# A change to a kernel

A Trainium2 kernel in raw Bass. Each change is traced through the code before it is run; then its result is given, and at the end why.

## The inputs

From the reference program:

~~~python
kernel_name = 'mk_gnn_preln_d4_gnn_r16_3c1c4b'
~~~

The reference program's inputs, by name, type and shape:

~~~text
x: float32 [3125, 128]
src: int32 [100000]
dst: int32 [100000]
edge_type_16: int32 [100000]
edge_weight: float32 [100000]
L0_gnn_W1: float32 [128, 128]
L0_gnn_a_src1: float32 [4, 32]
L0_gnn_a_dst1: float32 [4, 32]
L0_gnn_b1: float32 [128]
L0_gnn_W2: float32 [128, 128]
L0_gnn_a_src2: float32 [4, 32]
L0_gnn_a_dst2: float32 [4, 32]
L0_gnn_b2: float32 [128]
L1_gnn_weights: float32 [4, 128, 128]
L2_gnn_Wself1: float32 [128, 128]
L2_gnn_Wneigh1: float32 [128, 128]
L2_gnn_b1: float32 [128]
L2_gnn_Wself2: float32 [128, 128]
L2_gnn_Wneigh2: float32 [128, 128]
L2_gnn_b2: float32 [128]
L2_gnn_Wself3: float32 [128, 128]
L2_gnn_Wneigh3: float32 [128, 128]
L2_gnn_b3: float32 [128]
L2_gnn_Wskip1: float32 [128, 128]
L2_gnn_Wskip2: float32 [128, 128]
L2_gnn_g1: float32 [128]
L2_gnn_beta1: float32 [128]
L2_gnn_g2: float32 [128]
L2_gnn_beta2: float32 [128]
L2_gnn_g3: float32 [128]
L2_gnn_beta3: float32 [128]
L2_gnn_a1: float32 []
L2_gnn_a2: float32 []
L2_gnn_a3: float32 []
L3_gnn_edge_emb_W: float32 [16, 32]
L3_gnn_msg_W: float32 [128, 160]
L3_gnn_msg_b: float32 [128]
L3_gnn_upd_W: float32 [128, 128]
L3_gnn_upd_b: float32 [128]
L3_gnn_ln_g: float32 [128]
L3_gnn_ln_b: float32 [128]
~~~

## The kernel

This version passes the check below. Parts that the changes do not touch are left out, as marked.

~~~python
from contextlib import ExitStack
import concourse.bass as bass
from concourse import mybir
F32 = mybir.dt.float32
BF16 = mybir.dt.bfloat16
I32 = mybir.dt.int32
ALU = mybir.AluOpType
ACT = mybir.ActivationFunctionType
AX = mybir.AxisListType
N = 3125
D = 128
E = 100000
HEADS = 4
HC = D // HEADS
TYPES = 16
TP = 128
NT = 25
CH = 7
CW = 448
NP = CH * CW
TL = NP - (NT - 1) * TP
XL = N - (NT - 1) * TP
TS = N // NT
EC = 784
# ... lines 25 to 31 stand in the diff
class Order:
    def __init__(self, eng, sem):
        self.eng, self.sem, self.n, self.off = eng, sem, 0, 0
# ... lines 35 to 38 left out
    def add(self, ins):
# ... lines 40 to 43 left out
def sweep(eng, n, body):
    def at(t):
# ... lines 46 to 53 left out
def steps(eng, g, body, order=None, ordered=0, slots=2):
    turns = EC // g // slots
    for i in range(slots):
        body(i, i, i < 2)
    start = order.n if order else 0
    with eng.Fori(1, turns) as i:
        for u in range(slots):
            if order:
                order.off = (i - 1) * (slots * ordered)
            body(i * slots + u, u, False)
    if order:
        assert order.n == start + slots * ordered
        order.n, order.off = start + slots * ordered * (turns - 1), 0
def group(i, g):
    return slice(g * i, g * i + g) if isinstance(i, int) else bass.ds(i * g, g)
class EdgeSteps:
    def __init__(self, g, areas, dt, upto, ones, loaded, rows, eq_done, summed, targets, copied, added):
        self.g, self.upto, self.ones = g, upto, ones
        self.loaded, self.rows, self.eq_done, self.summed = loaded, rows, eq_done, summed
        self.targets, self.copied, self.added = targets, copied, added
        n, d = g * g * TP, g * TP
        size = n + 2 * d
        self.words = size if dt == F32 else (size + 1) // 2
        self.eq, self.diagonal, self.eqd = [], [], []
        for a in areas:
            a = a[:, 0:self.words] if dt == F32 else a[:, 0:self.words].bitcast(dt)
            self.eq.append(a[:, 0:n].rearrange("p (b n) -> p b n", b=g))
            self.diagonal.append(a[:, 0:n + d].rearrange("p (b n) -> p b n", b=g)[:, :, 0:TP])
            self.eqd.append(a[:, n + d:n + 2 * d].rearrange("p (b n) -> p b n", b=g))
def graph_layers(nc, x, src, dst, etype, eweight, W1, as1, ad1, b1, W2, as2, ad2, b2, LW,
# ... lines 84 to 86 left out
    with ExitStack() as ctx:
        def sb(name, shape, dt=F32):
            return ctx.enter_context(nc.sbuf_tensor(name, shape, dt))
        sems = {}
        def S(name):
            if name not in sems:
                sems[name] = ctx.enter_context(nc.semaphore(name))
            return sems[name]
        count_d = nc.dram_tensor("edge_count", [NP * NP + JUNK, 1], F32).ap()
# ... lines 96 to 103 stand in the diff
        X, Dinv, H, Sf, Df, P0, P1, P2, P3 = (arr(k) for k in range(9))
        seg = fm[0:TP, 5 * NP:9 * NP].rearrange("p (h n) -> p h n", h=HEADS)
        tiles = sb("tiles", [128, 3 * NP])
        A = [tiles[0:TP, s * NP:(s + 1) * NP] for s in range(3)]
        NM = sb("node_major", [TP, NT, D])
        hs = sb("stationary_tile", [TP, 3, D])
        edges = sb("edges", [TP, 3, EC], I32)
        srcI, dstI, typeI = (edges[:, k, :] for k in range(3))
# ... lines 112 to 121 left out
        def col(name):
            if name not in col_at:
                col_at[name] = len(col_at)
                assert len(col_at) <= 64
            return cols[:, col_at[name]:col_at[name] + 1]
        s8 = sb("s8", [TP, NT * HEADS])
        s2 = sb("s2", [TP, NT * HEADS])
        s1 = sb("s1", [TP, NT * HEADS])
# ... lines 130 to 137 stand in the diff
              for s in range(3)]
        smaxD = tiles[0:TP, 0:NT * D]
        accs = tiles[:, 8256:8256 + 2 * CW].rearrange("p (g n) -> p g n", g=2)
# ... lines 141 to 147 stand in the diff
        upto_b = sb("upto_b", [TP, TP], BF16)
        ones_b = sb("ones_b", [TP, 2], BF16)
# ... lines 150 to 159 stand in the diff
        jk = sb("junk_step", [TP, 2, GB])
# ... lines 161 to 176 stand in the diff
        SIN = [H, Df, Sf]
        NM_ATT, NM_V, NM_S, NM_MSG, NM_LAST = [1, 2], [3, 4, 5], [6, 7, 8], 9, 10
        SEG_ALL = [HEADS * NT * (k + 1) + 3 * HEADS for k in range(2)]
        BIG = ctx.enter_context(nc.psum_tensor("BIG", [128, CH, 512], F32))
# ... lines 181 to 186 stand in the diff
        ROWS = [(k, h) for k in range(2) for h in range(HEADS)]
        ROWS_AT = {0: ROWS[0:2], 22: ROWS[2:5], 23: ROWS[5:8]}
        def ch(a):
# ... lines 190 to 204 left out
        for n, _ in loads:
            mat(n)
        asel, adel, selA, selB, denA, denB = (mat(n) for n in ("asel", "adel", "selA", "selB", "denA", "denB"))
        pick = sb("pick", [128, HEADS, TP])
        weT = sb("weT", [32, D])
        type_part = sb("type_part", [TYPES, D])
# ... lines 211 to 214 left out
        def _(sp):
            full = (NT - 1) * TP
            sp.dma_start(NM[:, 0:NT - 1, :], x[0:full, :].rearrange("(t p) n -> p t n", p=TP)).then_inc(S("x_loaded"), 16)
            sp.dma_start(NM[0:XL, NT - 1, :], x[full:, :]).then_inc(S("x_loaded"), 16)
            sp.wait_ge(S("zero_tile"), 1)
            for m, flat, sem in ((count_m, count_d, "count_cleared"), (weight_m, weight_d, "weight_cleared")):
                with sp.Fori(0, NT - 1) as t:
# ... lines 222 to 230 stand in the diff
                        sp.wait_ge(S("seg_step"), t * HEADS + (HEADS * NT * k + HEADS))
                    else:
                        sp.wait_ge(S("tile_free"), t + (NT * (k - 2) + 1))
                    n = rows_of(t)
                    sp.dma_start(A[s][0:n, :], matrix[bass.ds(t * TP, TP), :] if not isinstance(t, int)
                                 else matrix[t * TP:t * TP + n, :]).then_inc(S(f"tile_in{s}"), 16)
                sweep(sp, k, body)
            def attention(layer):
                for q in range(CH):
                    base = 25 * (CH * layer + q)
                    def body(t, s, turn):
                        sp.wait_ge(S("w_made"), t + (base + 1))
                        n = rows_of(t)
                        rows_t = bass.ds(t * TP, TP) if not isinstance(t, int) else slice(t * TP, t * TP + n)
# ... lines 245 to 251 stand in the diff
                if layer:
                    sp.wait_ge(S("attended"), 1 * CH)
                stream(count_m, k)
                k += 1
                sp.wait_ge(S("seg_step"), SEG_ALL[layer])
                attention(layer)
            sp.wait_ge(S("attended"), 2 * CH)
            sp.wait_ge(S("weights_added"), 16 * EC)
            for j in range(3):
                stream(weight_m, k)
                k += 1
# ... lines 263 to 275 stand in the diff
        @block.gpsimd
        def _(pool):
            o = Order(pool, S("pool_order"))
            o(nc.gpsimd.memset(A[0], 0.0))
            pool.nop().then_inc(S("zero_tile"), 1)
# ... lines 281 to 285 left out
            pool.nop().then_inc(S("pads_made"), 1)
# ... lines 287 to 297 left out
            o(nc.gpsimd.affine_select(out=ident, in_=ident, compare_op=ALU.not_equal, fill=1.0,
                                      base=0, pattern=[[-1, 128]], channel_multiplier=1))
            o(nc.gpsimd.affine_select(out=upto[:, :], in_=upto[:, :], compare_op=ALU.is_ge, fill=0.0, base=0,
                                      pattern=[[1, TP]], channel_multiplier=-1))
# ... lines 302 to 307 left out
            for g, (sel, den) in enumerate(((selA, denA), (selB, denB))):
                for e in range(2):
                    f = slice(64 * g + HC * e, 64 * g + HC * e + HC)
# ... lines 311 to 317 stand in the diff
                pool.wait_ge(S("edge_targets"), i + 1)
                pool.wait_ge(S("edge_sums"), i + 1)
                if not (first and s == 0):
                    pool.wait_ge(S("counts_added"), i * (16 * GB))
                pool.nop(nofuse=True)
                for a in range(GB):
                    nc.gpsimd.indirect_dma_start(
                        out=count_d, out_offset=bass.IndirectOffsetOnAxis(ap=idx[:, s, a:a + 1], axis=0),
                        in_=vs[:, s, a, 3:4], in_offset=None, bounds_check=NP * NP + JUNK - 1,
                        compute_op=ALU.add).then_inc(S("counts_added"), 16)
            steps(pool, GB, scatter)
            pool.wait_ge(S("counts_added"), 16 * EC)
            pool.nop().then_inc(S("count_done"), 1)
            pool.wait_ge(S("weight_cleared"), 16 * (NT + 1))
            def scatter_weights(i, s, first):
                o(nc.gpsimd.tensor_copy(wvs[:, s, :], wsum[:, group(i, GB)]))
                o(nc.gpsimd.tensor_copy(wis[:, s, :], widx[:, group(i, GB)]))
                if not (first and s == 0):
                    pool.wait_ge(S("weights_added"), i * (16 * GB))
                pool.nop(nofuse=True)
                for a in range(GB):
                    nc.gpsimd.indirect_dma_start(
                        out=weight_d, out_offset=bass.IndirectOffsetOnAxis(ap=wis[:, s, a:a + 1], axis=0),
# ... lines 341 to 378 stand in the diff
            pe.nop().then_inc(S("hp_free"), 3)
            def mm(out_ap, lhsT, rhs, start=True, stop=True):
                return nc.tensor.matmul(out_ap, lhsT, rhs, start=start, stop=stop)
            def product(terms, ready, done, by_chunk=None):
                for sem, v in ready:
                    pe.wait_ge(S(sem), v)
                for b in range(CH):
                    if by_chunk:
                        pe.wait_ge(S(by_chunk[0]), by_chunk[1] + b + 1)
                    for j, (w, a) in enumerate(terms):
                        last = mm(big[:, b, :], w, chunk(a, b), j == 0, j == len(terms) - 1)
                    last.then_inc(S(done), 1)
# ... lines 391 to 393 left out
            def to_node_major(a, ready, strided=False):
                for sem, v in ready:
                    pe.wait_ge(S(sem), v)
                for t in range(NT):
                    n = TS if strided else rows_of(t)
                    nodes = slice(t, N, NT) if strided else slice(t * TP, t * TP + n)
                    last = nc.tensor.transpose(bigT[0:n, t, :], a[:, nodes], ident)
                last.then_inc(S("turned"), 1)
            def to_feature_major(ready):
                for sem, v in ready:
                    pe.wait_ge(S(sem), v)
                for t in range(NT):
                    n = TP if t < NT - 1 else XL
                    last = nc.tensor.transpose(BIG[:, t // 4, (t % 4) * TP:(t % 4) * TP + n], NM[0:n, t, :], ident[0:n, 0:n])
                last.then_inc(S("fm_turned"), 1)
            def key_rows(i, s, e):
                pe.wait_ge(S(e.loaded), i + 1)
                for a in range(e.g):
                    last = nc.tensor.transpose(turned_keys[s][:, a, :],
                                               ks[:, s, a:a + 1].to_broadcast([TP, TP]), ident[0:TP, 0:TP])
                last.then_inc(S(e.rows), 1)
            def count_equal(i, s, first, e):
                pe.wait_ge(S(e.eq_done), i * (e.g + 1) + (e.g + 1))
                if not first:
                    pe.wait_ge(S(e.copied), i - 1)
                    pe.wait_ge(S(e.targets), i - 1)
                for a in range(e.g):
                    mm(counted[s][:, a:a + 1], e.eqd[s][:, a, :], e.ones)
            def sum_values(s, e, value, width):
                for a in range(e.g):
                    for b in range(a + 1):
                        last = mm(BIG[0:TP, 4 + s, a * width:(a + 1) * width], e.eq[s][:, b, a * TP:(a + 1) * TP],
                                  value(b), b == 0, b == a)
                last.then_inc(S(e.summed), 1)
            def edge_results_read(e):
                n = EC // e.g
                pe.wait_ge(S(e.targets), n)
                pe.wait_ge(S(e.copied), n)
                pe.wait_ge(S(e.eq_done), (e.g + 1) * (n + 1))
            def aggregate(j):
                k = 2 + j
                def body(t, s, turn):
                    pe.wait_ge(S(f"tile_in{s}"), (turn + 1) * 16)
                    pe.wait_ge(S("hs_ready"), t + (25 * j + 1))
                    first, stop = isinstance(t, int) and t == 0, isinstance(t, int) and t == NT - 1
                    n = rows_of(t)
                    for b in range(CH):
                        last = mm(big[:, b, :], hs[0:n, s, :], A[s][0:n, b * CW:(b + 1) * CW], first, stop)
# ... lines 442 to 445 left out
            for layer in range(2):
# ... lines 447 to 458 left out
                if layer == 0:
# ... lines 460 to 467 left out
                    def degree(t, s, turn):
                        pe.wait_ge(S(f"tile_in{s}"), (turn + 1) * 16)
                        first, stop = isinstance(t, int) and t == 0, isinstance(t, int) and t == NT - 1
                        n = rows_of(t)
                        for b in range(CH):
                            last = mm(big[:, b, :], ones_m[0:n, :], A[s][0:n, b * CW:(b + 1) * CW], first, stop)
# ... lines 474 to 478 left out
                for t in range(NT):
# ... lines 480 to 482 left out
                    for h in range(HEADS):
                        last = nc.tensor.transpose(BIG[0:n, t % CH, h * TP:(h + 1) * TP],
# ... lines 485 to 487 left out
                for t in range(NT):
                    n = rows_of(t)
                    last = nc.tensor.transpose(BIG[:, t // 4, (t % 4) * TP:(t % 4) * TP + n],
# ... lines 491 to 498 left out
                def place(q):
# ... lines 500 to 509 left out
                for q in range(CH):
                    base = 25 * (CH * layer + q)
                    def body(t, s, turn):
                        if isinstance(t, int) and q + 1 < CH:
                            make_rows(q + 1, ROWS_AT.get(t, []))
                        pe.wait_ge(S("hp_made"), t * 2 + (2 * base + 2))
                        pe.wait_ge(S("w_made"), t + (base + 4))
                        first, stop = isinstance(t, int) and t == 0, isinstance(t, int) and t == NT - 1
                        n = rows_of(t)
                        for h in range(HEADS):
                            g, e = h // 2, h % 2
                            last = mm(att_sum[q % 2][g], hp[s][0:n, g, e * 128:(e + 1) * 128], U[s][0:n, h, :],
                                      first and e == 0, stop and e == 1)
                        last.then_inc(S("hp_free"), 1)
# ... lines 524 to 529 left out
            nc.tensor.transpose(SM[:, 0:128], mat("msgx"), ident)
            nc.tensor.transpose(SM[:, 128:256], mat("updW"), ident)
            nc.tensor.transpose(SM[0:32, 256:384], msge[:, :], ident)
# ... lines 533 to 538 stand in the diff
            product([(mat(f"LW{k}"), V[k]) for k in range(4)], [("v_ready", 4)], "lanczos_out")
            layer_norm(2)
            pe.wait_ge(S("w_copied"), 1)
            mm(SM[0:TYPES, 0:D], embT[:, :], weT[:, :], True, False)
            mm(SM[0:TYPES, 0:D], ones_m[0:1, 0:TYPES], msgb_row[:, :], False, True).then_inc(S("types_made"), 1)
            for j in range(3):
# ... lines 545 to 549 left out
                product([(mat(f"Wself{j + 1}"), SIN[j]), (mat(f"Wneigh{j + 1}"), P0)], [], "sage_out",
                        ("sage_agg", CH * j))
                layer_norm(3 + j)
# ... lines 553 to 575 stand in the diff
        @block.scalar
        def _(act):
            o = Order(act, S("act_order"))
            A_ = nc.scalar.activation
            turned = [0]
            def copy_nm(others=0, strided=False):
# ... lines 582 to 588 left out
                act.nop().then_inc(S("nm_ready"), 1)
            def layer_norm(k):
                for b in range(CH):
                    act.wait_ge(S("ln_cen"), CH * k + b + 1)
                    A_(chunk(LN[k][3], b), chunk(LN[k][1], b), ACT.Square).then_inc(S("ln_square"), 1)
# ... lines 594 to 629 left out
            for layer in range(2):
# ... lines 631 to 636 left out
                if layer == 0:
                    act.wait_ge(S("keys_made"), 1)
                    def load_key(i, s):
                        A_(ks[:, s, :], keyF[:, group(i, GB)], ACT.Copy).then_inc(S("edge_keys"), 1)
# ... lines 641 to 688 left out
                for q in range(CH):
                    base = 25 * (CH * layer + q)
                    def body(t, s, turn):
# ... lines 692 to 697 left out
                        for h in range(HEADS):
# ... lines 699 to 701 left out
                            A_(U[s][0:n, h, :], U[s][0:n, h, :], ACT.Exp, bias=sc).then_inc(S("exp_made"), 1)
# ... lines 703 to 710 left out
                for q in range(CH):
                    A_(chunk(P3, q), chunk(P3, q), ACT.Exp, scale=-1.0).then_inc(S("att_inverse"), 1)
# ... lines 713 to 718 left out
            A_(col("t1"), col("t0"), ACT.Sqrt).then_inc(S("norm2_root"), 1)
            for j in range(3):
                copy_nm()
# ... lines 722 to 727 stand in the diff
                    o(A_(embT[:, :], SM[0:32, 384:384 + TYPES], ACT.Copy))
                    act.nop().then_inc(S("w_copied"), 1)
                act.wait_ge(S("norm2"), j + 2)
                A_(col("t1"), col("t0"), ACT.Sqrt).then_inc(S("norm2_root"), 1)
            layer_norm(2)
            for j in range(3):
                copy_nm()
                copy_slots(3 + j)
                if j == 0:
                    act.wait_ge(S("types_made"), 1)
                    A_(type_part[:, :], SM[0:TYPES, 0:D], ACT.Copy).then_inc(S("types_copied"), 1)
                for b in range(CH):
                    act.wait_ge(S("sage_out"), CH * j + b + 1)
                    A_(chunk(P1, b), big[:, b, :], ACT.Identity, bias=col(f"sb{j + 1}")).then_inc(S("ln_in"), 1)
# ... lines 742 to 773 stand in the diff
        def _(dve):
            v = nc.vector
            o = Order(dve, S("dve_order"))
            dve.nop().then_inc(S("seg_step"), 3 * HEADS)
            dve.nop().then_inc(S("w_made"), 3)
            def signal(name):
                dve.nop().then_inc(S(name), 1)
# ... lines 781 to 786 left out
            def layer_norm(k, relu_to=None):
                src_arr, cen, dev, _ = LN[k]
                for b in range(CH):
                    dve.wait_ge(S("ln_mean"), CH * k + b + 1)
                    v.tensor_tensor(chunk(cen, b), chunk(src_arr, b), big[:, b, :], ALU.subtract).then_inc(S("ln_cen"), 1)
                for b in range(CH):
                    dve.wait_ge(S("ln_scale"), CH * k + b + 1)
                    if relu_to is not None:
                        ins = v.scalar_tensor_tensor(chunk(relu_to, b), chunk(cen, b), 0.0, chunk(dev, b), ALU.max, ALU.mult)
                    else:
                        ins = v.tensor_tensor(chunk(cen, b), chunk(cen, b), chunk(dev, b), ALU.mult)
# ... lines 798 to 811 left out
            def edge_steps(e):
                def equal(i, s, reused):
                    dve.wait_ge(S(e.rows), i + 1)
                    if reused:
                        dve.wait_ge(S(e.summed), i - 1)
                    for b in range(e.g):
                        v.tensor_scalar(e.eq[s][:, b, b * TP:].rearrange("p (a n) -> p a n", n=TP),
                                        turned_keys[s][:, b:e.g, :], ks[:, s, b:b + 1], None,
                                        ALU.is_equal, ALU.add, accum_out=same[:, s, b:b + 1]).then_inc(S(e.eq_done), 1)
                    dve.wait_ge(S(e.eq_done), i * (e.g + 1) + e.g)
                    v.tensor_tensor(e.eqd[s], e.diagonal[s], e.upto[:, :].unsqueeze(1).to_broadcast([TP, e.g, TP]),
                                    ALU.mult).then_inc(S(e.eq_done), 1)
                def body(i, s, first):
                    equal(i + 1, 1 - s, not (first and s == 0))
                    dve.wait_ge(S(e.summed), i + 1)
                    at = group(i, e.g)
                    o(v.tensor_tensor(jk[:, s, 0:e.g], same[:, s, 0:e.g], counted[s][:, 0:e.g], ALU.subtract))
                    if e is build_s:
                        o(v.scalar_tensor_tensor(junkW[:, at], jk[:, s, 0:e.g], 1.0, junkW[:, at], ALU.min, ALU.mult))
                        o(v.tensor_tensor(widx[:, at], junkW[:, at], keyW[:, at], ALU.add))
                        dve.wait_ge(S(e.copied), i + 1)
                        o(v.tensor_reduce(wsum[:, at], vs[:, s, :, 0:3], AX.X, ALU.add))
                    o(v.scalar_tensor_tensor(jk[:, s, 0:e.g], jk[:, s, 0:e.g], 1.0, junkD[:, at], ALU.min, ALU.mult))
                    if not first:
                        dve.wait_ge(S(e.added), i * (16 * e.g) - 16 * e.g)
# ... lines 837 to 846 stand in the diff
                signal("gat_sel")
                dve.wait_ge(S("turned"), 2 * layer + 1)
                for n, t in ((TP, slice(0, NT - 1)), (TL, slice(NT - 1, NT))):
# ... lines 850 to 854 left out
                if layer == 0:
                    o(v.tensor_copy(junk_f[:, :], junk_i[:, :]))
                    dve.wait_ge(S("weights_loaded"), 16 * len(EDGE_ROWS))
                    for a in (keyF, wF):
# ... lines 859 to 868 stand in the diff
                            o(v.tensor_tensor(wF, wF, w3[:, :, k], ALU.subtract))
                    signal("keys_made")
                    edge_steps(build_s)
                    dve.wait_ge(S("edge_keys"), EC // GB + 2)
                    dve.wait_ge(S("edge_values"), EC // GB + 2)
                    dve.wait_ge(S("count_done"), 1)
                def body(t, s, turn):
                    dve.wait_ge(S("mask_made"), t + (NT * layer + 1))
                    n = rows_of(t)
                    for h in range(HEADS):
                        if isinstance(t, int) and t == 0:
                            v.tensor_scalar(seg[:, h, :], A[s], s1[:, h:h + 1], None, ALU.subtract).then_inc(S("seg_step"), 1)
# ... lines 881 to 884 left out
                        v.scalar_tensor_tensor(seg[0:n, h, :], A[s][0:n, :], sc, seg[0:n, h, :], ALU.subtract, ALU.min).then_inc(S("seg_step"), 1)
# ... lines 886 to 929 left out
                for q in range(CH):
                    n = CH * layer + q
                    base = NT * n
                    def body(t, s, turn):
# ... lines 934 to 941 left out
                        v.scalar_tensor_tensor(U[s][0:nr], U[s][0:nr], 1.0, B[s][0:nr, :].unsqueeze(1).to_broadcast([nr, HEADS, CW]),
                                               ALU.min, ALU.mult).then_inc(S("w_made"), 1)
# ... lines 944 to 950 left out
                for q in range(CH):
                    dve.wait_ge(S("att_inverse"), CH * layer + q + 1)
                    v.tensor_tensor(chunk(P1, q), chunk(P2, q), chunk(P3, q), ALU.mult).then_inc(S("att_scaled"), 1)
# ... lines 954 to 958 left out
            square_sum(H, H, "t0")
            o(v.tensor_scalar(col("t0"), col("t0"), 1e-12, None, ALU.max))
            signal("norm2")
            dve.wait_ge(S("norm2_root"), 1)
# ... lines 963 to 968 stand in the diff
                o(v.tensor_scalar(col("alpha"), col("alpha"), -1.0, None, ALU.mult))
                o(v.scalar_tensor_tensor(ch(P1), ch(V[j]), col("alpha"), big, ALU.mult, ALU.add))
                signal("agg_read")
# ... lines 972 to 980 left out
            for b in range(CH):
                dve.wait_ge(S("lanczos_out"), b + 1)
                v.scalar_tensor_tensor(chunk(X, b), big[:, b, :], 0.0, chunk(X, b), ALU.max, ALU.add).then_inc(S("ln_in"), 1)
            layer_norm(2, H)
            dve.wait_ge(S("degree_inverse"), 1)
            for j in range(3):
# ... lines 987 to 995 left out
                for b in range(CH):
                    v.tensor_tensor(chunk(P0, b), big[:, b, :], chunk(Dinv, b), ALU.mult).then_inc(S("sage_agg"), 1)
                layer_norm(3 + j)
                o(v.tensor_scalar(P2, P2, col(f"g{j + 1}"), col(f"beta{j + 1}"), ALU.mult, ALU.add))
                o(v.tensor_scalar(P3, P2, 0.0, col(f"a{j + 1}"), ALU.min, ALU.mult))
                o(v.scalar_tensor_tensor((Sf, Df, P2)[j], P2, 0.0, P3, ALU.max, ALU.add))
# ... lines 1002 to 1023 stand in the diff
            for b in range(CH):
                dve.wait_ge(S("upd_out"), b + 1)
                v.scalar_tensor_tensor(chunk(P1, b), big[:, b, :], col("updb"), chunk(H, b), ALU.add, ALU.add).then_inc(S("ln_in"), 1)
# ... lines 1027 to 1054 left out
~~~

## The check

Each version is built for the chip and then run in the instruction-level simulator with its race detector on. The run must end, and the outputs must be finite and agree with the reference within bounds. A version can fail by a data race, a semaphore race, a deadlock, NaN or inf, wrong values, a read of memory that it has not written, or a refusal by the build. The simulator fills memory that was never written with NaN and refuses most reads of bytes that still belong to an earlier tile.

## Change 1, to the kernel above

~~~diff
--- before.py
+++ after.py
@@ -25,7 +25,11 @@
 EL = E - (TP - 1) * EC
 GB, GM = 8, 2
 JUNK = GB * TP
+NCH = 808
+TURNS = NCH // (4 * GM)
+TW, TN = 112, 28
 ABSENT = 1e30
+assert TW * TN == NP and NCH % (4 * GM) == 0 and NCH >= EC + NT - 1
 assert TS * NT == N and 0 < XL <= TL <= TP and 0 < EL <= EC and EC % (2 * GB) == 0 and EC % (4 * GM) == 0 and NT == 1 + 3 * 7 + 3
 def rows_of(t):
     return TL if isinstance(t, int) and t == NT - 1 else TP
@@ -96,8 +100,8 @@
         weight_d = nc.dram_tensor("edge_weight_sum", [NP * NP + JUNK, 1], F32).ap()
         count_m = count_d[0:NP * NP, :].rearrange("(n d) o -> n (d o)", d=NP)
         weight_m = weight_d[0:NP * NP, :].rearrange("(n d) o -> n (d o)", d=NP)
-        table_d = nc.dram_tensor("message_table", [TYPES * N, D], F32).ap()
-        agg_d = nc.dram_tensor("message_sum", [NP + JUNK, D], F32).ap()
+        table_d = nc.dram_tensor("message_table", [TYPES * NP, D], F32).ap()
+        rec_d = nc.dram_tensor("sorted_edges", [TP * NCH, 2], I32).ap()
         fm = sb("feature_major", [128, 9 * NP])
         def arr(k):
             return fm[:, k * NP:(k + 1) * NP]
@@ -130,8 +134,8 @@
         smax = sb("smax", [TP, NT, HEADS])
         ident, mean_m, ones_m, block_m = mat("ident"), mat("mean"), mat("ones"), mat("block")
         zeros = sb("zeros", [TP, 512])[:, :]
-        junk_i = sb("junk_i", [TP, 2 * GB], I32)
-        junk_f = sb("junk_f", [TP, 2 * GB])
+        junk_i = sb("junk_i", [TP, GB], I32)
+        junk_f = sb("junk_f", [TP, GB])
         U = [tiles[0:TP, s * 1792:(s + 1) * 1792].rearrange("p (h n) -> p h n", h=HEADS) for s in range(3)]
         B = [tiles[0:TP, 5376 + s * CW:5376 + (s + 1) * CW] for s in range(3)]
         hp = [tiles[0:TP, 6720 + s * 512:6720 + (s + 1) * 512].rearrange("p (g n) -> p g n", g=2)
@@ -141,7 +145,6 @@
         rows = fm[0:TP, 3 * NP:3 * NP + 4 * 1792].rearrange("p (s k h n) -> p s k h n", s=2, k=2, h=HEADS)
         e0, ecp = 5 * NP, EC + 2 * GB
         keyF, junkD, wF, keyW, junkW = (fm[0:TP, e0 + k * ecp:e0 + (k + 1) * ecp] for k in range(5))
-        gidx = wF.bitcast(I32)
         e1 = e0 + 5 * ecp
         w3 = fm[0:TP, e1:e1 + 3 * ecp // 2].bitcast(BF16).rearrange("p (c k) -> p c k", k=3)
         upto = sb("upto", [TP, TP])
@@ -150,10 +153,6 @@
         build_s = EdgeSteps(GB, [fm[0:TP, e1 + 3 * ecp // 2:9 * NP], tiles[0:TP, NP:3 * NP]], BF16, upto_b,
                             ones_b[:, 0:1], "edge_keys", "edge_rows", "edge_eq", "edge_summed", "edge_targets",
                             "edge_sums", "counts_added")
-        msg_s = EdgeSteps(GM, [fm[0:TP, e1 + s * 8 * GM * TP:9 * NP] for s in range(2)], F32, upto,
-                          ones_m[0:TP, 0:1], "msg_keys", "msg_rows", "msg_eq", "msg_summed", "msg_targets",
-                          "msg_sums", "messages_added")
-        assert msg_s.words <= 8 * GM * TP
         ks = sb("key_slot", [TP, 2, GB])
         ws = sb("value_slot", [TP, 2, GB, 4], BF16)
         vs = sb("sum_slot", [TP, 2, GB, 4])
@@ -161,16 +160,27 @@
         idx = sb("target", [TP, 2, GB], I32)
         same = sb("same_key", [TP, 2, GB])
         gs = sb("gather_index", [TP, 4, GM], I32)
-        wsum = sb("weight_sums", [TP, EC])
-        widx = sb("weight_targets", [TP, EC], I32)
+        wrec = sb("weights_then_records", [TP, 2 * NCH])
+        wsum, widx = wrec[:, 0:EC], wrec[:, NCH:NCH + EC].bitcast(I32)
+        rec = wrec[:, :].bitcast(I32).rearrange("p (c k) -> p c k", k=2)
         wvs = sb("weight_slot", [TP, 2, GB])
         wis = sb("weight_target_slot", [TP, 2, GB], I32)
-        TR = fm[0:TS, 3 * NP:3 * NP + TYPES * D].rearrange("p (k n) -> p k n", k=TYPES)
-        tab = [a.rearrange("p (t n) -> p t n", t=NT)
-               for a in (tiles[0:TS, 0:NT * D], tiles[0:TS, NT * D:2 * NT * D], fm[0:TS, 9 * NP - NT * D:9 * NP])]
-        assert e1 + 16 * GM * TP <= 9 * NP - NT * D
-        msg = tiles[0:TP, 0:4 * GM * D].rearrange("p (s b n) -> p s b n", s=4, b=GM)
-        summed = tiles[0:TP, 4 * GM * D:6 * GM * D].rearrange("p (s b n) -> p s b n", s=2, b=GM)
+        place_slot = sb("place_slot", [TP, 2, GB], I32)
+        rec_slot = sb("record_slot", [TP, 2, GB, 2], I32)
+        totals, prefix, chunks, starts = (sb(f"bucket_{n}", [TP, NT]) for n in ("totals", "prefix", "chunks", "starts"))
+        chunks_i = sb("bucket_chunks_i", [TP, NT], I32)
+        tile_at = sb("tile_of_chunk", [1, NCH], I32)
+        lane_row = sb("lane_row", [TP, TP])
+        bucket, mark, count, place = (fm[0:TP, 5 * NP + k * EC:5 * NP + (k + 1) * EC] for k in range(4))
+        lane = edges[:, :, :].rearrange("p k c -> p (k c)")[:, 0:NCH].bitcast(F32)
+        TR = fm[0:TW, 3 * NP:3 * NP + TYPES * D].rearrange("p (k n) -> p k n", k=TYPES)
+        tab = [a.rearrange("p (t n) -> p t n", t=TN)
+               for a in (tiles[0:TW, 0:TN * D], tiles[0:TW, TN * D:2 * TN * D], fm[0:TW, 9 * NP - TN * D:9 * NP])]
+        msg_x = fm[0:TW, 5 * NP:5 * NP + TN * D].rearrange("p (t n) -> p t n", t=TN)
+        hot = tiles[0:TP, 2 * TN * D:2 * TN * D + 4 * GM * TP].rearrange("p (s b n) -> p s b n", s=4, b=GM)
+        m0 = 2 * TN * D + 4 * GM * TP
+        msg = tiles[0:TP, m0:m0 + 4 * GM * D].rearrange("p (s b n) -> p s b n", s=4, b=GM)
+        assert m0 + 4 * GM * D <= 3 * NP
         LN = [(X, Sf, Df, Df), (X, P2, P3, P3), (X, P2, P3, P3), (P1, P2, P3, P3), (P1, P2, P3, P3),
               (P1, P2, P3, P3), (X, P2, P3, P3), (P1, P2, P3, P3)]
         V = [H, Sf, Df, P0]
@@ -181,6 +191,7 @@
         SM = ctx.enter_context(nc.psum_tensor("SM", [128, 512], F32))
         big = BIG[:, :, 0:CW]
         bigT = BIG[:, :, :].rearrange("p b (q n) -> p (b q) n", n=128)
+        flat = BIG[:, :, :].rearrange("p b n -> p (b n)")
         turned_keys = [bigT[0:TP, 8 * s:8 * s + 8, 0:TP] for s in range(2)]
         counted = [BIG[0:TP, 6, 0:GB], SM[0:TP, 0:GB]]
         att_sum = [[BIG[:, 0, 0:CW], BIG[:, 1, 0:CW]], [BIG[:, 6, 0:CW], SM[:, 0:CW]]]
@@ -222,9 +233,7 @@
                     sp.dma_start(m[bass.ds(t * TP, TP), :], A[0]).then_inc(S(sem), 16)
                 sp.dma_start(m[full:, :], A[0][0:TL, :]).then_inc(S(sem), 16)
                 sp.dma_start(flat[NP * NP:, :].rearrange("(p o) n -> p (o n)", p=TP), A[0][:, 0:GB]).then_inc(S(sem), 16)
-            for k in range(0, NP + JUNK, TP):
-                n = min(TP, NP + JUNK - k)
-                sp.dma_start(agg_d[k:k + n, :], A[0][0:n, 0:D]).then_inc(S("sums_cleared"), 16)
+            sp.dma_start(rec_d.rearrange("(p c) k -> p (c k)", p=TP), A[0][:, 0:2 * NCH].bitcast(I32)).then_inc(S("records_cleared"), 16)
             def stream(matrix, k):
                 def body(t, s, turn):
                     if k < 2:
@@ -245,7 +254,7 @@
                         sp.dma_start(B[s][0:n, :], count_m[rows_t, q * CW:(q + 1) * CW]).then_inc(S(f"block_in{s}"), 16)
                     sweep(sp, CH * layer + q, body)
             sp.wait_ge(S("weight_cleared"), 16 * (NT + 1))
-            sp.wait_ge(S("sums_cleared"), 16 * ((NP + JUNK + TP - 1) // TP))
+            sp.wait_ge(S("records_cleared"), 16)
             sp.wait_ge(S("count_done"), 1)
             k = 0
             for layer in range(2):
@@ -263,13 +272,13 @@
             for j in range(3):
                 stream(count_m, k)
                 k += 1
+            for s in range(2):
+                sp.wait_ge(S(f"records_sorted{s}"), 8 * EC)
+            sp.dma_start(wrec[:, :].bitcast(I32), rec_d.rearrange("(p c) k -> p (c k)", p=TP)).then_inc(S("records_loaded"), 16)
             for j in range(TYPES):
                 sp.wait_ge(S("table_made"), j + 1)
-                sp.dma_start(table_d[j * N:(j + 1) * N, :].rearrange("(p t) n -> p t n", p=TS),
+                sp.dma_start(table_d[j * NP:(j + 1) * NP, :].rearrange("(p t) n -> p t n", p=TW),
                              tab[j % 3]).then_inc(S(f"table_out{j % 3}"), 16)
-            sp.wait_ge(S("messages_done"), 1)
-            sp.dma_start(NM[:, 0:NT - 1, :], agg_d[0:full, :].rearrange("(t p) n -> p t n", p=TP)).then_inc(S("agg_loaded"), 16)
-            sp.dma_start(NM[0:XL, NT - 1, :], agg_d[full:N, :]).then_inc(S("agg_loaded"), 16)
             sp.wait_ge(S("nm_ready"), NM_LAST)
             sp.dma_start(out.rearrange("(p t) n -> p t n", p=TS), NM[0:TS, :, :]).then_inc(S("out_written"), 16)
             sp.wait_ge(S("out_written"), 16)
@@ -311,7 +320,6 @@
                     o(nc.gpsimd.tensor_copy(sel[64 * e:64 * e + HC, f], ident[64 * e:64 * e + HC, 64 * e:64 * e + HC]))
                     o(nc.gpsimd.memset(den[64 * e + HC:64 * e + HC + 1, f], 1.0))
             o(nc.gpsimd.iota(junk_i[:, 0:GB], pattern=[[TP, GB]], base=NP * NP, channel_multiplier=1))
-            o(nc.gpsimd.iota(junk_i[:, GB:2 * GB], pattern=[[TP, GB]], base=NP, channel_multiplier=1))
             pool.nop().then_inc(S("consts_made"), 1)
             pool.wait_ge(S("count_cleared"), 16 * (NT + 1))
             def scatter(i, s, first):
@@ -341,38 +349,37 @@
                         in_=wvs[:, s, a:a + 1], in_offset=None, bounds_check=NP * NP + JUNK - 1,
                         compute_op=ALU.add).then_inc(S("weights_added"), 16)
             steps(pool, GB, scatter_weights, o, 2)
-            pool.wait_ge(S("sums_cleared"), 16 * ((NP + JUNK + TP - 1) // TP))
+            pool.wait_ge(S("weights_added"), 16 * EC)
+            pool.wait_ge(S("records_cleared"), 16)
+            pool.wait_ge(S("places_made"), 1)
+            def sort_edges(i, s, first):
+                if not first:
+                    pool.wait_ge(S(f"records_sorted{s}"), i * (8 * GB) - 8 * GB * s)
+                    pool.nop(nofuse=True)
+                o(nc.gpsimd.tensor_copy(place_slot[:, s, :], dstI[:, group(i, GB)]))
+                o(nc.gpsimd.tensor_copy(rec_slot[:, s, :, :], edges[:, 0:3:2, group(i, GB)].rearrange("p k c -> p c k")))
+                pool.nop(nofuse=True)
+                for a in range(GB):
+                    nc.gpsimd.indirect_dma_start(
+                        out=rec_d, out_offset=bass.IndirectOffsetOnAxis(ap=place_slot[:, s, a:a + 1], axis=0),
+                        in_=rec_slot[:, s, a, :], in_offset=None, bounds_check=TP * NCH - 1).then_inc(S(f"records_sorted{s}"), 16)
+            steps(pool, GB, sort_edges, o, 2)
             for s in range(3):
                 pool.wait_ge(S(f"table_out{s}"), 16 * ((TYPES + 2 - s) // 3))
-            def gather(i, s):
+            def gather(s):
                 for a in range(GM):
                     nc.gpsimd.indirect_dma_start(
                         out=msg[:, s, a, :], out_offset=None, in_=table_d,
                         in_offset=bass.IndirectOffsetOnAxis(ap=gs[:, s, a:a + 1], axis=0)).then_inc(S(f"gathered{s}"), 16)
-            pool.wait_ge(S("gather_index"), 2)
-            gather(0, 0)
-            gather(1, 1)
-            def messages(i, s, first):
-                pool.wait_ge(S("gather_index"), i + 3)
-                if not first:
-                    pool.wait_ge(S("msg_summed"), i - 1)
-                pool.nop(nofuse=True)
-                gather(i + 2, (s + 2) % 4)
-                pool.wait_ge(S("msg_targets"), i + 1)
-                pool.wait_ge(S("msg_sums"), i + 1)
-                if not (first and s == 0):
-                    pool.wait_ge(S("messages_added"), i * (16 * GM))
-                pool.nop(nofuse=True)
-                for a in range(GM):
-                    nc.gpsimd.indirect_dma_start(
-                        out=agg_d, out_offset=bass.IndirectOffsetOnAxis(ap=idx[:, s % 2, a:a + 1], axis=0),
-                        in_=summed[:, s % 2, a, :], in_offset=None, bounds_check=NP + JUNK - 1,
-                        compute_op=ALU.add).then_inc(S("messages_added"), 16)
-            steps(pool, GM, messages, slots=4)
-            pool.wait_ge(S("messages_added"), 16 * EC)
-            for s in range(2):
-                pool.wait_ge(S(f"gathered{s}"), 16 * GM * (EC // GM // 4 + 1))
-            pool.nop().then_inc(S("messages_done"), 1)
+            for s in range(4):
+                pool.wait_ge(S("gather_index"), s + 1)
+                gather(s)
+            with pool.Fori(1, TURNS) as i:
+                for s in range(4):
+                    pool.wait_ge(S("gather_index"), i * 4 + (s + 1))
+                    pool.wait_ge(S("messages_summed"), i * 4 + (s - 3))
+                    pool.nop(nofuse=True)
+                    gather(s)
         @block.tensor
         def _(pe):
             pe.nop().then_inc(S("tile_free"), 3)
@@ -533,6 +540,10 @@
             nc.tensor.transpose(SM[0:32, 384:384 + TYPES], emb[:, :], ident[0:TYPES, 0:TYPES]).then_inc(S("w_turned"), 1)
             for j in range(3):
                 to_node_major(V[j], [("v_ready", j + 1)])
+                if j == 0:
+                    pe.wait_ge(S("bucket_totals"), 1)
+                    mm(SM[:, 448:448 + NT], upto[:, :], totals[:, :])
+                    mm(SM[:, 480:480 + NT], ones_m, totals[:, :]).then_inc(S("bucket_sums"), 1)
                 pe.wait_ge(S("nm_ready"), NM_V[j])
                 aggregate(j)
                 pe.wait_ge(S("agg_read"), j + 1)
@@ -553,23 +564,28 @@
             layer_norm(6)
             pe.wait_ge(S("h3_ready"), 1)
             pe.wait_ge(S("types_copied"), 1)
-            for t in range(NT):
-                last = mm(bigT[0:TS, t, :], H[:, t:N:NT], asel)
+            for t in range(TN):
+                last = mm(bigT[0:TW, t, :], H[:, t:NP:TN], asel)
             last.then_inc(S("msg_x"), 1)
             pe.wait_ge(S("nm_ready"), NM_MSG)
             for k in range(TYPES):
-                last = mm(bigT[0:TS, k, :], ident[0:TYPES, k:k + 1].to_broadcast([TYPES, TS]), type_part[:, :])
+                last = mm(bigT[0:TW, k, :], ident[0:TYPES, k:k + 1].to_broadcast([TYPES, TW]), type_part[:, :])
             last.then_inc(S("msg_t"), 1)
             pe.wait_ge(S("table_types_copied"), 1)
-            key_rows(0, 0, msg_s)
-            def messages(i, s, first):
-                key_rows(i + 1, 1 - s % 2, msg_s)
-                count_equal(i, s % 2, first, msg_s)
-                pe.wait_ge(S(f"gathered{s}"), i * (4 * GM) + (16 * GM - 4 * GM * s))
-                sum_values(s % 2, msg_s, lambda b: msg[:, s, b, :], D)
-            steps(pe, GM, messages, slots=4)
-            edge_results_read(msg_s)
-            to_feature_major([("agg_loaded", 32)])
+            for b in range(CH):
+                nc.tensor.matmul(BIG[:, b, :], zeros[:, 0:D], zeros, start=True, stop=False, skip_group_check=True)
+            pe.wait_ge(S("tiles_made"), 1)
+            with pe.Fori(0, TURNS) as i:
+                _, at = nc.values_load_multi_w_load_instructions(
+                    tile_at[0:1, group(i, 4 * GM)], engines=[mybir.EngineType.PE], min_val=0, max_val=(NT - 1) * TP,
+                    skip_runtime_bounds_check_because="a count of at most 24 bucket starts, times 128")
+                for s in range(4):
+                    pe.wait_ge(S(f"gathered{s}"), i * (16 * GM) + 16 * GM)
+                    pe.wait_ge(S("lanes_made"), i * 4 + (s + 1))
+                    for a in range(GM):
+                        last = nc.tensor.matmul(flat[:, bass.ds(at[s * GM + a], TP)], msg[:, s, a, :], hot[:, s, a, :],
+                                                start=False, stop=False, skip_group_check=True)
+                    last.then_inc(S("messages_summed"), 1)
             product([(adel, P0)], [("agg_scaled", 1)], "upd_out")
             layer_norm(7)
             to_node_major(X, [("x_final", 1)], strided=True)
@@ -722,6 +738,7 @@
                 copy_slots(j)
                 if j == 0:
                     act.wait_ge(S("w_turned"), 1)
+                    act.wait_ge(S("bucket_sums_read"), 1)
                     o(A_(asel, SM[:, 0:128], ACT.Copy))
                     o(A_(adel, SM[:, 128:256], ACT.Copy))
                     o(A_(weT[:, :], SM[0:32, 256:384], ACT.Copy))
@@ -742,32 +759,22 @@
                 layer_norm(3 + j)
             layer_norm(6)
             act.wait_ge(S("msg_x"), 1)
-            o(A_(NM[0:TS, :, :], bigT[0:TS, 0:NT, :], ACT.Copy))
+            o(A_(msg_x, bigT[0:TW, :, :], ACT.Copy))
             act.nop().then_inc(S("nm_ready"), 1)
             act.wait_ge(S("msg_t"), 1)
-            A_(TR, bigT[0:TS, 0:TYPES, :], ACT.Copy).then_inc(S("table_types_copied"), 1)
+            A_(TR, bigT[0:TW, 0:TYPES, :], ACT.Copy).then_inc(S("table_types_copied"), 1)
             for k in range(TYPES):
                 act.wait_ge(S("table_sum"), k + 1)
                 A_(tab[k % 3], tab[k % 3], ACT.Relu).then_inc(S("table_made"), 1)
-            act.wait_ge(S("dst_made"), 1)
+            act.wait_ge(S("records_loaded"), 16)
             def index_slot(i, s):
-                A_(gs[:, s, :], gidx[:, group(i, GM)], ACT.Copy).then_inc(S("gather_index"), 1)
-            for i in range(4):
-                index_slot(i, i)
-            def load_key(i, s):
-                A_(ks[:, s, 0:GM], keyF[:, group(i, GM)], ACT.Copy).then_inc(S("msg_keys"), 1)
-            load_key(0, 0)
-            load_key(1, 1)
-            def messages(i, s, first):
-                act.wait_ge(S("msg_eq"), i * (GM + 1) + GM)
-                load_key(i + 2, s % 2)
-                act.wait_ge(S(f"gathered{s}"), i * (4 * GM) + (16 * GM - 4 * GM * s))
-                index_slot(i + 4, s)
-                act.wait_ge(S("msg_summed"), i + 1)
-                if not first:
-                    act.wait_ge(S("messages_added"), i * (16 * GM) - 16 * GM)
-                A_(summed[:, s % 2, :, :], BIG[0:TP, 4 + s % 2, 0:GM * D].rearrange("p (a n) -> p a n", a=GM), ACT.Copy).then_inc(S("msg_sums"), 1)
-            steps(act, GM, messages, slots=4)
+                A_(gs[:, s, :], rec[:, group(i, GM), 0], ACT.Copy).then_inc(S("gather_index"), 1)
+            for s in range(4):
+                index_slot(s, s)
+            with act.Fori(0, TURNS - 1) as i:
+                for s in range(4):
+                    act.wait_ge(S(f"gathered{s}"), i * (16 * GM) + 16 * GM)
+                    index_slot(i * 4 + (s + 4), s)
             layer_norm(7)
             copy_nm(strided=True)
         @block.vector
@@ -837,10 +844,54 @@
                     v.tensor_tensor(idx[:, s, 0:e.g], jk[:, s, 0:e.g], keyF[:, at], ALU.add).then_inc(S(e.targets), 1)
                 equal(0, 0, False)
                 steps(dve, e.g, body, o, 5 if e is build_s else 2)
-            def junk_steps(g, at, junk=junkD, key=keyF):
+            def junk_steps(g, junk, key):
                 for a in range(g):
                     cut = slice(a, EC, g)
-                    o(v.tensor_scalar(junk[:, cut], key[:, cut], -1.0, junk_f[:, at + a:at + a + 1], ALU.mult, ALU.add))
+                    o(v.tensor_scalar(junk[:, cut], key[:, cut], -1.0, junk_f[:, a:a + 1], ALU.mult, ALU.add))
+            def rank_edges():
+                one = ones_m[:, 0:1].to_broadcast([TP, EC])
+                mark_i = mark.bitcast(I32)
+                o(v.tensor_scalar(mark_i, dstI, 7, None, ALU.logical_shift_right))
+                o(v.tensor_copy(bucket, mark_i))
+                for b in range(NT):
+                    o(v.tensor_scalar(mark, bucket, float(b), None, ALU.is_equal, ALU.add, accum_out=totals[:, b:b + 1]))
+                signal("bucket_totals")
+                dve.wait_ge(S("bucket_sums"), 1)
+                o(v.tensor_tensor(prefix[:, :], SM[:, 448:448 + NT], totals[:, :], ALU.subtract))
+                o(v.tensor_scalar(chunks_i[:, :], SM[:, 480:480 + NT], float(TP - 1), None, ALU.add))
+                signal("bucket_sums_read")
+                o(v.tensor_scalar(chunks_i[:, :], chunks_i[:, :], 7, None, ALU.logical_shift_right))
+                o(v.tensor_copy(chunks[:, :], chunks_i[:, :]))
+                o(v.tensor_tensor_scan(starts[:, :], ones_m[:, 0:1].to_broadcast([TP, NT]), chunks[:, :], 0.0, ALU.mult, ALU.add))
+                o(v.tensor_tensor(starts[:, :], starts[:, :], chunks[:, :], ALU.subtract))
+                o(v.scalar_tensor_tensor(prefix[:, :], starts[:, :], float(TP), prefix[:, :], ALU.mult, ALU.add))
+                o(v.tensor_scalar(prefix[:, :], prefix[:, :], -1.0, None, ALU.add))
+                for b in range(NT):
+                    o(v.tensor_scalar(mark, bucket, float(b), None, ALU.is_equal))
+                    o(v.tensor_tensor_scan(count, one, mark, prefix[:, b:b + 1], ALU.mult, ALU.add))
+                    if b == 0:
+                        o(v.tensor_tensor(place, mark, count, ALU.mult))
+                    else:
+                        o(v.tensor_tensor(mark, mark, count, ALU.mult))
+                        o(v.tensor_tensor(place, place, mark, ALU.add))
+                o(v.scalar_tensor_tensor(srcI, typeI, float(NP), srcI, ALU.mult, ALU.add))
+                o(v.scalar_tensor_tensor(typeI, bucket, -float(TP), dstI, ALU.mult, ALU.add))
+                o(v.tensor_scalar(typeI, typeI, 1.0, None, ALU.add))
+                o(v.tensor_copy(dstI, place))
+                o(v.tensor_scalar(mark_i, dstI, 7, None, ALU.logical_shift_right))
+                o(v.tensor_scalar(dstI, dstI, TP - 1, None, ALU.bitwise_and))
+                o(v.scalar_tensor_tensor(dstI, dstI, float(NCH), mark_i, ALU.mult, ALU.add))
+                signal("places_made")
+                number, tile = P0[0:1, 0:NCH], P0[0:1, NCH:2 * NCH]
+                one = ones_m[0:1, 0:1].to_broadcast([1, NCH])
+                o(v.tensor_tensor_scan(number, one, one, -1.0, ALU.mult, ALU.add))
+                o(v.tensor_scalar(tile, number, starts[0:1, 1:2], None, ALU.is_ge))
+                for b in range(2, NT):
+                    o(v.scalar_tensor_tensor(tile, number, starts[0:1, b:b + 1], tile, ALU.is_ge, ALU.add))
+                o(v.tensor_scalar(tile_at[:, :], tile, float(TP), None, ALU.mult))
+                one = ones_m[:, 0:1].to_broadcast([TP, TP])
+                o(v.tensor_tensor_scan(lane_row[:, :], one, one, 0.0, ALU.mult, ALU.add))
+                signal("tiles_made")
             for layer in range(2):
                 o(v.tensor_scalar(asel, block_m, col("as1" if layer == 0 else "as2"), None, ALU.mult))
                 o(v.tensor_scalar(adel, block_m, col("ad1" if layer == 0 else "ad2"), None, ALU.mult))
@@ -859,10 +910,10 @@
                         o(v.memset(a[:, EC:], 0.0))
                     o(v.tensor_copy(keyF[:, 0:EC], dstI))
                     o(v.scalar_tensor_tensor(keyF[:, 0:EC], srcI, float(NP), keyF[:, 0:EC], ALU.mult, ALU.add))
-                    junk_steps(GB, 0)
+                    junk_steps(GB, junkD, keyF)
                     o(v.tensor_copy(keyW[:, 0:EC], srcI))
                     o(v.scalar_tensor_tensor(keyW[:, 0:EC], dstI, float(NP), keyW[:, 0:EC], ALU.mult, ALU.add))
-                    junk_steps(GB, 0, junkW, keyW)
+                    junk_steps(GB, junkW, keyW)
                     for k in range(3):
                         o(v.tensor_copy(w3[:, :, k], wF))
                         if k < 2:
@@ -963,6 +1014,7 @@
             o(v.reciprocal(col("t2"), col("t1")))
             o(v.tensor_scalar(H, H, col("t2"), None, ALU.mult))
             signal("v_ready")
+            rank_edges()
             for j in range(3):
                 dve.wait_ge(S("tile_free"), NT * (j + 1) + 3)
                 o(v.tensor_tensor_reduce(ch(P2), big, ch(V[j]), 1.0, 0.0, ALU.mult, ALU.add, col("alpha")))
@@ -1002,22 +1054,25 @@
             add_to_x(P2)
             layer_norm(6, H)
             signal("h3_ready")
-            o(v.tensor_copy(keyF[:, 0:EC], dstI))
-            o(v.memset(keyF[:, EC:], 0.0))
-            junk_steps(GM, GB)
-            o(v.memset(gidx[:, EC:], 0))
-            o(v.scalar_tensor_tensor(gidx[:, 0:EC], typeI, float(N), srcI, ALU.mult, ALU.add))
-            signal("dst_made")
             dve.wait_ge(S("nm_ready"), NM_MSG)
             dve.wait_ge(S("table_types_copied"), 1)
             for k in range(TYPES):
                 if k >= 3:
                     dve.wait_ge(S(f"table_out{k % 3}"), 16 * (k // 3))
-                v.tensor_tensor(tab[k % 3], NM[0:TS, :, :], TR[:, k, :].unsqueeze(1).to_broadcast([TS, NT, D]),
+                v.tensor_tensor(tab[k % 3], msg_x, TR[:, k, :].unsqueeze(1).to_broadcast([TW, TN, D]),
                                 ALU.add).then_inc(S("table_sum"), 1)
-            edge_steps(msg_s)
-            dve.wait_ge(S("msg_keys"), EC // GM + 2)
-            dve.wait_ge(S("fm_turned"), 2)
+            dve.wait_ge(S("records_loaded"), 16)
+            o(v.tensor_copy(lane, rec[:, :, 1]))
+            def lanes(i, s):
+                v.tensor_tensor(hot[:, s, :, :], lane_row[:, :].unsqueeze(1).to_broadcast([TP, GM, TP]),
+                                lane[:, group(i, GM)].unsqueeze(2).to_broadcast([TP, GM, TP]), ALU.is_equal).then_inc(S("lanes_made"), 1)
+            for s in range(4):
+                lanes(s, s)
+            with dve.Fori(1, TURNS) as i:
+                for s in range(4):
+                    dve.wait_ge(S("messages_summed"), i * 4 + (s - 3))
+                    lanes(i * 4 + s, s)
+            dve.wait_ge(S("messages_summed"), 4 * TURNS)
             from_turned(ALU.mult, P0, Dinv)
             o(v.memset(P0[:, N:NP], 0.0))
             signal("agg_scaled")
~~~

### Trace

1. The hunks, in order.
   - Constants: NCH=808, TURNS=101, TW=112, TN=28, and an assert.
   - DRAM: `table_d` grows to 16·3136 rows, and `rec_d` replaces `agg_d`.
   - SBUF: `junk_i` and `junk_f` shrink, and `gidx` and `msg_s` go. `wrec` holds wsum/widx, then the records. New are the slots, bucket tiles, `tile_at`, `lane_row` and the overlays `bucket/mark/count/place`, `lane`, `msg_x`, `hot`; `tab` and `msg` are laid out anew.
   - PSUM: `flat` over BIG.
   - SP: clears `rec_d`, loads the records, writes the tables. The aggregate load goes.
   - Pool: `sort_edges`, and gathers over four slots.
   - PE: bucket sums in SM, table products, zeroed BIG, dynamic accumulation.
   - ACT: `bucket_sums_read`, `msg_x`, index slots.
   - DVE: `rank_edges`, `lanes`.

2. Capacity. The edges are 128·784 = 100352 = 784·128. Rounding 25 buckets up adds at most 24 chunks, so 808 suffices. TURNS = 808/8 = 101. `H[:, t:NP:TN]` has 3136/28 = 112 columns, which is TW.

3. Overlays.
   - `bucket..place` fill 5NP to 6NP, exactly P0. `tab[0]` is tiles 0:3584, `tab[1]` 3584:7168, `hot` 7168:8192 and `msg` 8192:9216, within 9408.
   - `tab[2]` is fm 24640:28224, in P2 and P3. `msg_x` is 15680:19264, in P0 and P1. TR is 9408:11456, in Sf. None of these meet.
   - Are old contents needed? `msg_x` is written by ACT after sem `msg_x`, which follows `h3_ready`; by then only H, X and Dinv matter. P0 becomes V[3] only after `rank_edges`, on the same engine.

4. Added SBUF: wrec +192 B, slots 192, bucket tiles 500, `tile_at` 3232, `lane_row` 512, junk −64, so about 4.5 KiB. The `mat` list is left out, so the total cannot be formed. The large printed tiles (fm 112896, tiles 37632, NM 12800, edges 9408, wrec 6464) come to 179200 B of the roughly 208 KiB the Trainium skill's SBUF page gives as usable. A refusal for space is not shown.

5. Ranking.
   - `upto` keeps i ≥ p, so upto.T@totals is an inclusive sum over partitions; subtracting `totals` makes it exclusive. `ones_m` gives the bucket totals on every partition.
   - (total+127)>>7 gives the chunks. The scan 1·state+chunks, less chunks, gives the starts. `prefix` = 128·start + exclusive − 1, and the scan of `mark` adds 1 at the first member, so places begin at 128·start.
   - The largest value stays below 103424, under the 2^24 that the Trainium skill's Vector page sets for exact integers. The row is (place&127)·808 + place>>7: the lane becomes the partition and the chunk the column.

6. Is srcI or dstI changed before it is used? srcI becomes type·3136+src; typeI becomes dst−128·bucket+1; only then does dstI take `place`. The record uses `edges[:, 0:3:2, ...]`, meaning srcI and typeI. Correct. Cleared records hold index 0 and lane 0. `lane_row` scans to 1..128, so lane 0 matches nothing and adds zero.

7. `tile_at`: chunk c counts the starts of buckets 1..24 that are ≤ c. Empty buckets share a start and the last wins. Chunks past the end give 24, so offset 3072, and 3072+128 = 3200 < 3584. Multiples of 128 never cross a 512-column bank.

8. SM sharing. PE puts the weight transposes in SM 0:400, then `mm` writes 448:473 and 480:505. A start flag clears bits but keeps data, by the Trainium skill's PSUM page, so the transposes survive. DVE reads SM after `bucket_sums`, and ACT reads after `act.wait_ge(S("bucket_sums_read"), 1)`. Does ACT collide with DVE or PE? That wait closes it. PE's later `types_made` writes wait for `w_copied`.

9. Can that chain stall? DVE signals `v_ready`, then `bucket_totals`. PE turns V[0], waits for `bucket_totals`, multiplies and signals `bucket_sums`. DVE continues while PE goes on to `nm_ready`, which comes from ACT's `copy_nm` ahead of its new wait. No cycle appears.

10. Sorting counts. At i=2, s=0 the wait is 128; at i=3, s=1 it is 192−64 = 128; at i=97, s=1 it is 6208−64 = 6144 = 48·128. Each is every increment so far issued for its slot, so no partial completions mix. SP waits for 8·784 = 6272 = 49·128. `steps(..., o, 2)` matches two `o` calls. Scatters in flight hit unique rows.

11. `wrec` reuse. Pool's copies of `wsum` and `widx` precede `weights_added` and the sort; SP's load follows both `records_sorted` waits. `lane` overwrites `edges` after `records_loaded`, so after Pool's copies. `A[0]` is read by the clear, and `records_cleared` is waited for before streaming.

12. Message loop.
    - GM=2 makes 32 increments per slot per turn. PE at i=0 waits for 32, at i=50 for 1632, at i=100 for 3232. ACT runs i=0..99 and rewrites `gs` after the same count, its last index group being 403.
    - Pool at i=1, s=0 needs `gather_index` 5 and `messages_summed` 1; at i=100, s=3 it needs 404 and 400. DVE uses the same summed count before rewriting `hot`.
    - Could a later gather meet an earlier wait? The next gather into a slot needs PE's sum and ACT's index, so no.

13. Accumulation. Seven start matmuls of zeros cover all 512 columns on 128 partitions of banks 0..6, setting the bits; later start=False matmuls add, even across interleaved tiles. BIG's prior reader is ACT, closed by `table_types_copied`. Operands msg [128,128] and hot [128,128] give features by nodes, the layout `to_feature_major` used. DVE waits for 4·101 = 404 before reading. The `fm_turned` wait leaves with its producer.

14. Table. `msg_x` plus TR is written over 112×28×128, and `table_d` rows j·3136+28p+t match the index type·3136+src. Gathers wait for 6, 5 and 5 outputs times 16. `nm_ready` still reaches 9, then 10 for the output.

15. Register loads: `tile_at` is written by DVE before `tiles_made`, and PE waits before the loop. The loader's build behaviour is not shown; its bounds agree with step 7.

16. No fault was found on the printed lines. The riskiest new access is the dynamic PSUM accumulation, closed by the zeroing matmuls, `table_types_copied` and the 404 wait. Remaining doubt lies with the register loader, group checking and hidden space totals. The forecast is a pass.

Verdict before the run: it passes the check (chance of passing: 78 in 100).

### Result

The version passed the check. It also gave the right result on a Trainium2 chip.

## Why change 1 passed

A near version failed with a data race:

~~~text
PsumBankConflict: PSUM bank conflict (core 0): Activation READ(SM) and the earlier DVE READ(SM) both use PSUM bank 7, partitions 0-31, and nothing orders them: the earlier instruction is DVE instruction #3683 and engine Activation is only synchronized with DVE instructions through #3681.
Prior Instruction I-13680 : DVE TensorScalarPtr wait:S[dve_order]>=634 out=[dt.int32@bucket_chunks_i_set:[[25, 128], [1, 25]]] in=[dt.float32@SM_set+480:[[512, 128], [1, 25]], 127] op0=AluOpType.add reverse0=False op1=AluOpType.bypass reverse1=False apply_transpose=False is_tensor_scalar_addr=False is_scalar_tensor_tensor=False is_tensor_tensor_scan=False negate_second_output=False  update:S[dve_order]++1
[cut]
~~~

From that version to this one (the hunks that bear on the fault; 2 others are left out):

~~~diff
--- before.py
+++ after.py
@@ -736,4 +739,5 @@
                 if j == 0:
                     act.wait_ge(S("w_turned"), 1)
+                    act.wait_ge(S("bucket_sums_read"), 1)
                     o(A_(asel, SM[:, 0:128], ACT.Copy))
                     o(A_(adel, SM[:, 128:256], ACT.Copy))
@@ -856,4 +860,5 @@
                 o(v.tensor_tensor(prefix[:, :], SM[:, 448:448 + NT], totals[:, :], ALU.subtract))
                 o(v.tensor_scalar(chunks_i[:, :], SM[:, 480:480 + NT], float(TP - 1), None, ALU.add))
+                signal("bucket_sums_read")
                 o(v.tensor_scalar(chunks_i[:, :], chunks_i[:, :], 7, None, ALU.logical_shift_right))
                 o(v.tensor_copy(chunks[:, :], chunks_i[:, :]))
~~~

The easiest place to break is `SM`. DVE reads it at 448 and 480 in `rank_edges`, while ACT copies `SM[:, 0:128]` and its neighbours. The columns are disjoint, but the bank is the same. The Trainium skill's PSUM page says two engines on one bank and quadrant collide, reads against reads included.

`w_turned` orders ACT only behind PE's transposes, which come before the bucket products. It says nothing about DVE's later reads.

The near version had neither `signal("bucket_sums_read")` nor `act.wait_ge(S("bucket_sums_read"), 1)`. Its message names DVE's read of `SM_set+480` into `bucket_chunks_i` (I-13680) against an Activation read of `SM`, in bank 7, partitions 0-31. ACT was synchronized with DVE only through #3681, and that read is #3683. The ACT instruction is not named; it is likely the `asel` copy, the first after `w_turned`.

In the passing version the signal stands after both DVE reads of `SM`, and ACT waits for it before its first copy. The signal sits on a `nop`, which that page does not count as a completion signal. The printed `dve_order` wait and increment suggest that `Order` covers this, but its body is left out. The race detector accepted the order, and the chip run gave the right result.

The trace in hindsight. The forecast was right. Step 8 decided it: it asked whether ACT collides with DVE in `SM` and quoted the ACT wait that closes this. It did not examine the `nop` that carries the signal. Step 4 could not total the space because the `mat` list is left out, and step 15 rested on the unseen loader. The pass settles both doubts, and the group-checking doubt of step 16. The near version's run confirms that the pair in step 8 is a real conflict without its wait.

To carry over. When a change adds a reader on a second engine to a PSUM bank that another engine already reads, check for an order between the two engines even if the columns are disjoint, and check that the signal comes after the last read it must cover.
